# A change to a kernel

A Trainium2 kernel in raw Bass. Each change is traced through the code before it is run; then its result is given, and at the end why.

## The inputs

From the reference program:

~~~python
kernel_name = 'mk_decoder_postln_d1_seqx_r4_9bbc1a'
~~~

The reference program's inputs, by name, type and shape:

~~~text
x: float32 [8, 256, 512]
ctx_512: float32 [8, 256, 128]
L0_attn_Wq: float32 [512, 512]
L0_attn_Wk: float32 [512, 128]
L0_attn_Wv: float32 [512, 128]
L0_attn_Wo: float32 [512, 512]
L0_xattn_Wq: float32 [512, 512]
L0_xattn_Wkv_expand: float32 [1024, 128]
L0_xattn_Wout: float32 [512, 512]
L0_ffn_amp_w: float32 [512, 512]
L0_ffn_amp_b: float32 [512]
L0_ffn_ph_w: float32 [512, 512]
L0_ffn_ph_b: float32 [512]
L0_ffn_ent_w: float32 [2, 512, 2048]
L0_ffn_ent_b: float32 [2, 2048]
L0_ffn_ent_pw: float32 [2, 2048, 512]
L0_ffn_ent_pb: float32 [2, 512]
L0_ffn_path_w: float32 [2, 2, 512, 512]
L0_ffn_path_b: float32 [2, 2, 512]
L0_ffn_phase: float32 [2, 2, 512]
L0_ffn_ln3_g: float32 [2, 512]
L0_ffn_ln3_b: float32 [2, 512]
L0_ffn_ln4_g: float32 [2, 512]
L0_ffn_ln4_b: float32 [2, 512]
~~~

## The kernel

This version passes the check below. Parts that the changes do not touch are left out, as marked.

~~~python
from contextlib import ExitStack
import concourse.bass as bass
from concourse import mybir
F32 = mybir.dt.float32
F32R = mybir.dt.float32r
BF16 = mybir.dt.bfloat16
ALU = mybir.AluOpType
ACT = mybir.ActivationFunctionType
AX = mybir.AxisListType
P = 128
B, S, D = 8, 256, 512
L = 128
NH, HD = 16, 32
NKV = 4
KT = D // P
TT = S // P
# ... lines 17 to 21 left out
BT = 4
# ... lines 23 to 30 left out
KV = NKV * HD
OFF_K = 0
OFF_V = OFF_K + KT * KV
OFF_Q = OFF_V + KT * KV
OFF_WO = OFF_Q + KT * D
W_ATT = OFF_WO + KT * D
OFF_CKV, OFF_CQ, OFF_COUT = 0, OFF_Q, OFF_WO
# ... lines 38 to 41 left out
class Plan:
    def __init__(self, full, drained, s_hi=None):
        self.full, self.drained = full + [s_hi], drained + [None]
        self.base = [1] * len(self.full)
        self.count = [0] * len(self.full)
        self.per = [0] * len(self.full)
        self.at = {}
        self.ring = 0
    def after(self, it=0):
        p = Plan(self.full[:-1], self.drained[:-1], self.full[-1])
# ... lines 52 to 55 left out
        self.per = list(self.count)
# ... lines 57 to 59 left out
        self.at[name] = (bank, self.count[bank])
    def take_hi(self, name):
        self.take(("hi", name), len(self.full) - 1)
    def bank(self, name):
        return self.at[name][0]
    def value(self, it, name):
        bank, k = self.at[name]
        return it * self.per[bank] + (self.base[bank] + k)
    def begin(self, eng):
        for sem in self.full + self.drained:
            if sem is not None:
                eng.sem_inc(sem, 1)
class Banks:
    def __init__(self, eng, plan, it):
        self.eng, self.plan, self.it = eng, plan, it
    def wait_free(self, name):
        self.eng.wait_ge(self.plan.drained[self.plan.bank(name)], self.plan.value(self.it, name) - 1)
    def wait_full(self, name):
        self.eng.wait_ge(self.plan.full[self.plan.bank(name)], self.plan.value(self.it, name))
    def wait_hi(self, name):
        self.wait_full(("hi", name))
    def wait_drained(self, name):
        self.eng.wait_ge(self.plan.drained[self.plan.bank(name)], self.plan.value(self.it, name))
    def filled(self, name, ins):
        ins.then_inc(self.plan.full[self.plan.bank(name)], 1)
    def drain(self, name, ins):
        ins.then_inc(self.plan.drained[self.plan.bank(name)], 1)
def wait_alone(eng, sem, value, s_passed):
    eng.wait_ge(sem, value)
    eng.sem_inc(s_passed, 1)
def split_products(t, out, lhs, rhs, kts, first=True, last=True):
# ... lines 91 to 95 left out
def build(nc, A):
    with ExitStack() as whole:
        def sem(name):
            return whole.enter_context(nc.semaphore(name))
        def sb(ctx, name, shape, dt=F32):
            return ctx.enter_context(nc.sbuf_tensor(name, shape, dt))
        banks = [whole.enter_context(nc.psum_tensor(f"bank{i}", [P, 512], F32)) for i in range(8)]
# ... lines 103 to 107 left out
        s_const, s_passed = sem("s_const"), sem("s_passed")
        with ExitStack() as ctx:
            attention_phase(nc, ctx, sb, sem, A, banks, zone, zone_raw, xb0, ident, s_const, s_passed)
        with ExitStack() as ctx:
            ffn_phase(nc, ctx, sb, sem, A, banks, zone, xb0, ident, s_passed)
class Turn:
    def __init__(self, before, own, after, base, r=None, stride=0):
        self.before, self.own, self.after = before, own, after
        self.base, self.r, self.stride = base, r, stride
        self.par = base % 2
        self.unit, self.units = 0, 0
    def lin(self, per, off=0):
        const = per * self.base + off
        return const if self.r is None else self.r * (per * self.stride) + const
    def groups(self, first, per=1, off=0):
        return self.lin(per * NG, per * (first + 1) + off)
    def steps(self):
        return NG if self.own else 2
    def copied_by_scalar(self):
        return (0,) if self.own == "self" else (0, 1)
    def scored(self, i):
        return self.own is not None
    def turned(self, i):
        return i > 0 if self.before is None else (self.own is not None or i == 0)
    def closed(self, i):
        return i > 1 if self.before is None else (self.own is not None or i < 2)
    def group_kind(self, i):
        return self.own if i >= 0 else self.before
    def fillers(self, i):
        own, after = self.own, self.after
# ... lines 138 to 154 stand in the diff
            out[0] += [U, U, ("cq", 2), U]
            if wo == "wo":
                out[1] += [U, ("cq", 3), U, ("wo", 0), ("cv", 0), ("cv", 1), ("x1t", 0), U, ("x1t", 1)]
                out[2] += [U, ("wo", 1), ("ck", 0), U, ("cq", 0)]
                out[3] += [U, U, ("cq", 1), ("ck", 1)]
            else:
                out[1] += [U, ("cq", 3), U, ("cv", 0), ("cv", 1), ("x1t", 0), ("x1t", 1)]
                out[2] += [U, ("wout", 0), ("ck", 0), U, ("cq", 0)]
                out[3] += [U, ("wout", 1), U, ("cq", 1), ("ck", 1)]
        elif own == "cross":
# ... lines 165 to 171 left out
        n = self.unit
        for j, slot in enumerate(out):
            told = []
            for name in slot:
                if name != U:
                    told.append(name)
                    continue
                told.append(("fu", n))
                row = {1: n // 4 * 2 + 3, 3: n // 4 * 2 + 4}.get(n % 4, NL * ET)
                if row < NL * ET:
                    told.append(("sp", row))
                n += 1
# ... lines 184 to 241 stand in the diff
    RR = 3
    raw = sb(ctx, "raw", [P, RR, 2, D])
    GR = 2 * RR
    gate_raw = raw[:, :, :, :].rearrange("p k z d -> p (k z) d")
    xT_raw = raw[:, 1, :, :].rearrange("p z (k s) -> p (z k) s", s=S)
    bias_sum = sb(ctx, "bias_sum", [P, D])
# ... lines 248 to 250 left out
    xT = sb(ctx, "xT", [P, 2, 2, KT, S], F32R)
    ctx_raw = sb(ctx, "ctx_raw", [P, S])
    ctxT = sb(ctx, "ctxT", [P, 2, S], F32R)
    stage = sb(ctx, "stage", [P, HG, 2, S], F32R)
    kstage = sb(ctx, "kstage", [P, 2, 2 * S], F32R)
    K3 = 3 * HD
    q3 = sb(ctx, "q3", [P, NG, HG, S], F32R)
    k3 = sb(ctx, "k3", [P, NG // 2, HG, 2, S], F32R)
    sv = sb(ctx, "sv", [P, 2, TT, KV])
    bias_sums = [bias_sum[:, :], sv[:, :, :, :].rearrange("p b t k -> p (b t k)")]
    cv = sb(ctx, "cv", [P, TT, D])
    PW = S // 2 + S
    UNITS = "ABC"
# ... lines 264 to 269 left out
    rT = sb(ctx, "rT", [P, 2, S])
# ... lines 271 to 278 left out
    mask = sb(ctx, "mask", [P, S])
# ... lines 280 to 288 left out
    s_xT, s_ctx, s_x, s_x1 = sem("s_xT"), sem("s_ctx"), sem("s_x"), sem("s_x1")
    s_xo = sem("s_xo")
    s_x0, s_xh, s_xs = sem("s_x0"), sem("s_xh"), sem("s_xs")
    s_ch, s_cs = sem("s_ch"), sem("s_cs")
    s_qst = [sem(f"s_qst{i}") for i in range(HG)]
    s_kst = sem("s_kst")
    s_S, s_max, s_exp, s_T = sem("s_S"), sem("s_max"), sem("s_exp"), sem("s_T")
    s_cp = [sem(f"s_cp{u}") for u in "ABC"]
    s_rden, s_wide = sem("s_rden"), sem("s_wide_r")
    s_O, s_rT, s_o = sem("s_O"), sem("s_rT"), sem("s_o")
# ... lines 299 to 305 stand in the diff
        pr.count(pro.at, pro.hi_at, name)
    first = Turn(None, "self", "self", 0)
    selfs = [Turn("self", "self", "self", 1), Turn("self", "self", "self", 2)]
    last_self = Turn("self", "self", "cross", B - 1)
    first_cross = Turn("self", "cross", "cross", B)
    crosses = [Turn("cross", "cross", "cross", n) for n in range(B + 1, 2 * B - 1)]
    last_cross = Turn("cross", "cross", None, 2 * B - 1)
    flush = Turn("cross", None, None, 2 * B)
    ROUNDS = (B - 2) // 2
    unit_at, unit_turn = 0, {}
    for ts in ([first], selfs, [last_self], [first_cross], *([t] for t in crosses), [last_cross], [flush]):
        for t in ts:
            if len(ts) == 2:
                t.r, t.rounds, t.stride = 0, ROUNDS, 2
            t.unit = unit_at
            t.fillers(0)
            unit_at += t.units
            for i in range(t.steps()):
                unit_turn.update({name[1]: t for name in t.fillers(i) if name[0] == "fu"})
        pr.turn(ts)
    assert unit_at == 2 * ET * NL
    def every_turn(eng, body):
# ... lines 328 to 338 left out
    U = len(UNITS)
# ... lines 340 to 370 left out
    with nc.Block() as block:
        @block.sync
        def _(q):
            xT_of = A["xT"].rearrange("(k p) (b s) -> b p k s", p=P, b=B)
            ctx_of = A["ctxT"].rearrange("p (b s) -> b p s", b=B)
            x_of, x1_of, x2_of = (A[n].rearrange("b (t p) d -> b p t d", p=P) for n in ("x", "x1", "x2"))
            def load_weights(n):
                k = w_raw[n].shape[1] // A[n].shape[1]
                q.dma_start(w_raw[n].rearrange("p (k n) -> p k n", k=k), A[n].rearrange("(k p) n -> p k n", p=P)).then_inc(s_wraw[n], 16)
# ... lines 380 to 386 left out
            def load_row(row):
# ... lines 388 to 391 left out
                for z, n in enumerate(("ent_wT", "ent_pw")):
                    q.dma_start(raw[:, row % RR, z, :], A[n][l, kt * P:(kt + 1) * P, :]).then_inc(s_fraw[row % RR], 16)
            def load_gate(g):
# ... lines 395 to 400 left out
                q.dma_start(gate_raw[:, g % GR, :], A["gate_w"][w, c * P:(c + 1) * P, :]).then_inc(s_graw[g % GR], 16)
            def sum_out(t, n):
# ... lines 403 to 405 left out
                q.dma_start(A["fd"][l, 0][:, m, :], acc[:, m, :]).then_inc(s_fd[m], 16)
                if m == KT - 1:
                    wait_alone(q, s_fb, ET * (l + 1), s_passed)
                    q.dma_start(A["fd"][l, 0][:, KT, :], bias_sums[l]).then_inc(s_fd[KT], 16)
            def path_index(t):
                return t.par, (t.base // 2 if t.r is None else t.r + t.base // 2)
            def load_path(t):
                wait_alone(q, s_pst, t.lin(16), s_passed)
                l, k = path_index(t)
                q.dma_start(pair, A["path_w"][l][k]).then_inc(s_pw, 16)
            def store_path(t):
                wait_alone(q, s_pc, t.lin(1, 1), s_passed)
                l, k = path_index(t)
                q.dma_start(A["fd"][l, 1].rearrange("p k d -> k p d")[k], pair[:, 0, :]).then_inc(s_pst, 16)
            q.dma_start(xT_raw, xT_of[0]).then_inc(s_xT, 16)
            q.dma_start(wave16, A["phase"]).then_inc(s_phase, 16)
# ... lines 422 to 424 left out
            def store(t):
                wait_alone(q, s_norm, t.lin(TT), s_passed)
                to = x1_of[t.lin(1, -1)] if t.before == "self" else x2_of[t.lin(1, -1 - B)]
                q.dma_start(to, xres[:, :, :]).then_inc(s_xo, 16)
                wait_alone(q, s_xo, t.lin(16), s_passed)
            def stack_q(t, name, n):
# ... lines 431 to 433 left out
                if n.base > 0:
                    wait_alone(q, s_S, n.lin(U * NG, U * (i + 1 - NG)), s_passed)
                for row, part in enumerate((0, 1, 0)):
                    q.dma_start(q3[row:K3:3, i, :, :].bitcast(F32), stage[:, i, part, :].bitcast(F32)).then_inc(s_qst[i], 16)
            def stack_k(t, name, n):
# ... lines 439 to 441 left out
                if kind == "sk" and n.base > 1:
                    wait_alone(q, s_S, n.lin(U * NG, -U * NG), s_passed)
                if kind == "ck":
                    wait_alone(q, s_S, n.lin(U * NG, U * (2 * i + 2 - NG)), s_passed)
                for row, part in enumerate((0, 0, 1)):
                    rows = slice(row, K3, 3)
                    if kind == "sk":
                        q.dma_start(k3[rows, n.par, :, 1, :].bitcast(F32), kstage[:, part, 0:S].bitcast(F32)).then_inc(s_kst, 16)
# ... lines 450 to 453 left out
            def stack(t, name):
# ... lines 455 to 457 left out
                elif name[0] in ("sq", "cq"):
# ... lines 459 to 461 left out
            def body(t):
                if t is first:
                    wait_alone(q, s_xs, 1, s_passed)
                    q.dma_start(xT_raw, xT_of[1]).then_inc(s_xT, 16)
                if t is last_self:
# ... lines 467 to 470 left out
                if t in (first_cross, crosses[0]):
                    if t is first_cross:
                        pr.wait_full(q, last_self, ("x1t", TT - 1))
                        q.sem_inc(s_passed, 1)
                    else:
                        wait_alone(q, s_wlo, C_OUTPUTS, s_passed)
                    q.dma_start(x1b[:, :, :], x1_of[t.lin(1, 1 - B)]).then_inc(s_x1, 16)
                if t.own == "cross" and t.after == "cross":
# ... lines 479 to 487 stand in the diff
                    if i == 0 and t is first:
                        load_weights("w_o")
                        q.dma_start(ctx_raw[:, :], ctx_of[0]).then_inc(s_ctx, 16)
                        q.dma_start(eb[:, :].rearrange("p (l k) -> p l k", l=NL), A["ent_b"].rearrange("l p k -> p l k")).then_inc(s_eb, 16)
                        wait_alone(q, s_mod, MOD_LINKS, s_passed)
                        q.dma_start(A["mod"].rearrange("(n p) -> n p", p=P), wave16).then_inc(s_modst, 16)
                    if i == 1 and t is first:
                        wait_alone(q, s_modst, 16, s_passed)
                        q.dma_start(modb, A["mod"].partition_broadcast(P).rearrange("p (n d) -> p n d", d=D)).then_inc(s_modb, 16)
                        q.dma_start(pair, A["path_w"][0][0]).then_inc(s_pw, 16)
                    if i == 2 and t is first:
                        load_piece(0)
                        load_piece(1)
                        q.dma_start(acc[:, :, :], A["path_b"].rearrange("l w d -> (l w d)").partition_broadcast(P).rearrange("p (n d) -> p n d", d=D)).then_inc(s_pb, 16)
                    if i == 1 and t.own == "self" and t.after == "self" and t is not first:
                        load_path(t)
                    if t is last_self and i == 0:
# ... lines 505 to 508 left out
                    if t is last_self and i == 1:
                        for l in range(NL):
                            wait_alone(q, s_pbm, 2 * l + 2, s_passed)
                            q.dma_start(A["fd"][l, 1][:, KT, :], acc[:, NP * l, :]).then_inc(s_pbst, 16)
                        wait_alone(q, s_xs, B, s_passed)
                        for row in range(RR - 1):
                            load_row(row)
                    if t is first_cross and i in (1, 2):
                        if i == 1:
                            pr.wait_full(q, t, ("x1t", TT - 1))
# ... lines 519 to 521 left out
                    if t in crosses[:-1] and i == 2:
                        pr.wait_full(q, t, ("x1t", TT - 1))
                        q.sem_inc(s_passed, 1)
                        q.dma_start(x1b[:, :, :], x1_of[t.lin(1, 2 - B)]).then_inc(s_x1, 16)
# ... lines 526 to 528 left out
                    if t is last_cross and i == 1:
                        for m in range(KT):
                            wait_alone(q, s_fd[m], 16 * NL, s_passed)
                        q.dma_start(acc[:, :, :], A["x2"].rearrange("(n b) (t p) d -> n p (b t) d", p=P, b=BT // TT)[0]).then_inc(s_xb0, 16)
                for i in range(t.steps()):
                    for name in t.fillers(i):
                        if name[0] == "sp":
                            if name[1] == 0:
                                store_path(t)
                                wait_alone(q, s_pst, 16 * B, s_passed)
# ... lines 539 to 555 left out
        def _(g):
# ... lines 557 to 564 left out
            def split(hi, lo, raw, s_h, s_l, n, parts=1):
# ... lines 566 to 573 left out
            HALF = D // 2
            halves = (slice(0, HALF), slice(HALF, D))
            def body(t):
# ... lines 577 to 581 left out
                def split_output(i):
                    n = t.groups(i)
                    wait_alone(g, s_o, n, s_passed)
                    par = t.par if i >= 0 else 1 - t.par
                    split(oT[:, par, 0, i % NG, :], oT[:, par, 1, i % NG, :], o32[:, i % 2, :], s_oh, s_os, n)
                def split_x():
                    wait_alone(g, s_xT, t.lin(16, 32), s_passed)
                    split(xT[:, 1 - t.par, 0, :, :], xT[:, 1 - t.par, 1, :, :], xT_raw, s_xh, s_xs, t.lin(1, 1), parts=KT)
                def split_ctx():
# ... lines 591 to 593 left out
                    wait_alone(g, s_ctx, t.lin(16, 32 - 16 * B), s_passed)
# ... lines 595 to 608 left out
                def gate_lo(n):
                    g.wait_ge(s_ghi, n + 1)
                    for k in range(2):
                        at, of = slice(n * D + k * HALF, n * D + (k + 1) * HALF), halves[k]
                        ins = g.tensor_tensor(gates[:, 1, at], gate_raw[:, n % GR, of], gates[:, 0, at].bitcast(F32), ALU.subtract)
                    ins.then_inc(s_glo, 1)
                def path():
                    n = t.lin(1)
                    wait_alone(g, s_pw, t.lin(16, 16), s_passed)
                    if t is first:
                        g.wait_ge(s_modb, 16)
                    for w in range(NP):
                        for c in halves:
                            ins = g.tensor_tensor(pair[:, w, c], pair[:, w, c], modb[:, NP * t.par + w, c], ALU.mult)
                    ins.then_inc(s_pm, 1)
                    wait_alone(g, s_pm, t.lin(1, 1), s_passed)
# ... lines 625 to 637 left out
                for i in range(t.steps()):
                    if t.turned(i):
                        copies(i - 1)
                    if t.closed(i):
                        split_output(i - 2)
                    if t.own == "self" and i == (2 if t is last_self else 3):
# ... lines 644 to 650 stand in the diff
                            rstd_of(name)
                        elif name[0] == "sp":
                            row_lo(name[1])
                        elif name[0] == "gs":
                            gate_lo(name[1])
                    if i == 1 and t.after == "cross":
# ... lines 657 to 659 left out
        def _(s):
            def weights(first, last):
                for n in range(first, last):
# ... lines 663 to 665 left out
                    else:
                        m = n - OUTPUTS
                        off, (src, s_home, value) = CROSS_PIECES[m][2], piece_home(m)
                        s.wait_ge(s_home, value)
                    s.activation(W[:, 0, off:off + D], src, ACT.Copy).then_inc(s_whi, 1)
            def hi(t, name, out, scale=1.0):
                pr.wait_full(s, t, name)
                src = pr.tile(t, name, banks)[:, 0:512 if len(out.shape) == 3 else out.shape[1]]
                if len(out.shape) == 3:
                    src = src.rearrange("p (k s) -> p k s", k=KT)
                s.activation(out, src, ACT.Copy, scale=scale).then_inc(pr.s_hi, 1)
            def values(t, name, out):
                pr.wait_full(s, t, name)
                pr.drain(t, name, s.activation(out, pr.tile(t, name, banks)[:, 0:out.shape[1]], ACT.Copy))
            def projection(t, name):
                kind, i = name
                if kind in ("sq", "cq"):
                    uses = t.lin(LOADS, LOADS if i < 2 else 0)
# ... lines 684 to 686 left out
                elif kind == "sk":
                    if t.base >= 0:
                        s.wait_ge(s_kst, t.lin(LOADS, LOADS))
                    hi(t, name, kstage[:, 0, 0:S])
                elif kind == "ck":
                    s.wait_ge(s_kst, t.lin(2 * LOADS, LOADS * (B + i) - 2 * LOADS * (B - 1)))
# ... lines 693 to 700 stand in the diff
                    row_hi(i)
                elif kind == "gs":
                    if i == 0:
                        pr.wait_full(s, unit_turn[unit_at - 1], ("fu", unit_at - 1))
                    s.wait_ge(s_graw[i % GR], 16 * (i // GR + 1))
                    s.activation(gates[:, 0, i * D:(i + 1) * D], gate_raw[:, i % GR, :], ACT.Copy).then_inc(s_ghi, 1)
            def row_hi(row):
                if row == 0:
                    s.wait_ge(s_wlo, OUTPUTS)
                if row == 2:
                    s.wait_ge(s_wlo, OUTPUTS + PARKED)
                    s.wait_ge(s_pc, B)
# ... lines 713 to 716 left out
                s.activation(tiles[:, row % 4, 0, :, :], raw[:, row % RR, :, :], ACT.Copy).then_inc(s_fhi, 1)
            s.wait_ge(s_mod, MOD_LINKS - 1)
            s.activation(wave16, wave16, ACT.Sin).then_inc(s_sin, 1)
            s.wait_ge(s_xT, 16)
            s.activation(xT[:, 0, 0, :, :], xT_raw, ACT.Copy).then_inc(s_x0, 1)
            weights(0, QUERIES)
# ... lines 723 to 729 stand in the diff
                            s.wait_ge(s_T, t.groups(i - 2, U, u + 1))
                        s.wait_ge(s_max, t.groups(i - 1, U, u + 1))
                        heads = range(HG) if u == 0 else range(2 * (u - 1), 2 * u)
                        width, qt = (P, 0) if u == 0 else (S, 1)
                        for c, j in enumerate(heads):
                            ins = s.activation(prob[:, u, c * width:(c + 1) * width], banks[u][:, c * width:(c + 1) * width], ACT.Exp,
                                               scale=-1.0, bias=nmax[:, i % 2, qt, j:j + 1], accum_out=den[:, i % 2, qt, j:j + 1])
                        ins.then_inc(s_exp, 1)
                    def copy(u):
                        s.wait_ge(s_T, t.groups(i - 2, U, u + 1))
                        bank = banks[T_BANKS[(U * (i - 1) + u) % 2]]
                        if u == 0:
                            if t.closed(i):
                                s.wait_ge(s_O, t.groups(i - 2))
                            out, src = probT[:, :, 0:P], bank[:, :].rearrange("p (j q) -> p j q", j=HG)
                        else:
                            out, src = probT[:, 2 * (u - 1):2 * u, P:PW], bank[:, :].rearrange("p (j q) -> p j q", j=2)
                        s.activation(out, src, ACT.Copy).then_inc(s_cp[u], 1)
                    for u in range(U):
                        if u in t.copied_by_scalar() and t.turned(i):
# ... lines 750 to 761 stand in the diff
                    for name in t.fillers(i):
                        projection(t, name)
                    if t is first_cross and i == 2:
                        pr.wait_full(s, t, ("wo", TT - 1))
                    weights(*split_at(t, i, False))
            every_turn(s, body)
        @block.vector
        def _(v):
            def weights(first, last):
                for n in range(first, last):
# ... lines 772 to 777 left out
            def lo(t, name, hi, out, scale=1.0):
                pr.wait_hi(v, t, name)
                src = pr.tile(t, name, banks)[:, 0:512 if len(out.shape) == 3 else out.shape[1]]
                if len(out.shape) == 3:
                    src = src.rearrange("p (k s) -> p k s", k=KT)
                pr.drain(t, name, v.scalar_tensor_tensor(out, src, scale, hi.bitcast(F32), ALU.mult, ALU.subtract))
            def projection(t, name):
                kind, i = name
                if kind in ("sq", "cq"):
                    lo(t, name, stage[:, i, 0, :], stage[:, i, 1, :], SCALE)
                elif kind == "sk":
                    lo(t, name, kstage[:, 0, 0:S], kstage[:, 1, 0:S])
                elif kind == "ck":
                    lo(t, name, kstage[:, 0, :], kstage[:, 1, :])
# ... lines 792 to 797 stand in the diff
                    add_unit(t, name)
            def row_bias(row):
                l, kt = divmod(row, ET)
                if row == 0:
                    v.wait_ge(s_eb, 16)
# ... lines 803 to 810 left out
            def add_unit(t, name):
# ... lines 812 to 823 left out
                pr.drain(t, name, ins)
# ... lines 825 to 842 left out
            v.tensor_tensor(xT[:, 0, 1, :, :], xT_raw, xT[:, 0, 0, :, :].bitcast(F32), ALU.subtract).then_inc(s_xs, 1)
# ... lines 844 to 847 left out
            def body(t):
                def maxima(i, u):
                    wait_alone(v, s_S, t.groups(i - 1, U, u + 1), s_passed)
                    width, qt = (P, 0) if u == 0 else (S, 1)
                    for c, j in enumerate(range(HG) if u == 0 else range(2 * (u - 1), 2 * u)):
                        scored = banks[u][:, c * width:(c + 1) * width]
                        ins = v.tensor_tensor_reduce(scored, scored, mask[:, S - width:S], scale=-1.0, scalar=3e38, op0=ALU.add, op1=ALU.min,
                                                     accum_out=nmax[:, i % 2, qt, j:j + 1])
                    ins.then_inc(s_max, 1)
                def probT_tile(i, u):
                    v.wait_ge(s_T, t.groups(i - 1, U, u + 1))
                    bank = banks[T_BANKS[(U * i + u) % 2]]
                    v.tensor_copy(probT[:, 2 * (u - 1):2 * u, P:PW], bank[:, :].rearrange("p (j q) -> p j q", j=2)).then_inc(s_cp[u], 1)
                def reciprocals(i):
                    v.wait_ge(s_exp, t.groups(i, U))
# ... lines 863 to 869 stand in the diff
                    v.tensor_tensor(o32[:, i % 2, :], bank[:, 0:S], rT[:, i % 2, :], ALU.mult).then_inc(s_o, 1)
                def step(i):
                    for u in range(U):
                        if t.scored(i):
# ... lines 874 to 880 stand in the diff
                def add_and_measure(name):
                    kind, i = name
                    n = t.lin(TT, i + 1 - TT)
                    pr.wait_full(v, t, name)
                    v.wait_ge(s_x, t.lin(16))
                    ins = v.tensor_tensor(xres[:, i, :], pr.tile(t, name, banks)[:, :], xres[:, i, :], ALU.add)
                    pr.drain(t, name, ins)
# ... lines 888 to 896 left out
                for i in range(t.steps()):
# ... lines 898 to 902 left out
                    for name in t.fillers(i):
                        if name[0] in ("wo", "wout"):
# ... lines 905 to 907 left out
                        elif name[0] != "gs":
                            projection(t, name)
                    if ready and i == t.steps() - 1:
                        normalise(*ready)
                    weights(*split_at(t, i, False))
            every_turn(v, body)
# ... lines 914 to 931 stand in the diff
                                                  lambda h, c: weight(off, h, c, 0, D), range(KT)))
            def fused(t, name):
                n = name[1]
# ... lines 935 to 941 stand in the diff
                                     lambda h, k: tiles[:, (row + k) % 4, h, 1, :], range(2), last=not starts)
                if starts:
                    ins = t_.matmul(bank[:, cols], ident[:, :], ident[:, :], start=False, stop=True, skip_group_check=True)
                pr.filled(t, name, ins)
            def projection(t, name):
                kind, i = name
                tok, own, nxt = slice(i * P, (i + 1) * P), t.par, 1 - t.par
                if kind == "sk":
                    t_.wait_ge(s_xs, t.lin(1, 2))
                    feature_major(t, name, lambda h, c: W[:, h, OFF_K + c * KV:OFF_K + (c + 1) * KV], lambda h, c: xT[:, nxt, h, c, :], range(KT))
                elif kind == "sv":
                    token_major(t, name, lambda h, c: xT[:, own, h, c, tok], lambda h, c: W[:, h, OFF_V + c * KV:OFF_V + (c + 1) * KV], range(KT), KV)
                elif kind in ("sq", "cq"):
                    par, off = nxt if i < 2 else own, OFF_Q if kind == "sq" else OFF_CQ
                    if kind == "cq" and i == 0:
                        for u in range(TT):
                            pr.wait_drained(t_, t, ("x1t", u))
                    feature_major(t, name, lambda h, c: weight(off, h, c, i * P, P), lambda h, c: xT[:, par, h, c, :], range(KT))
# ... lines 960 to 966 stand in the diff
                    pr.filled(t, name, ins)
                elif kind == "cv":
                    token_major(t, name, lambda h, c: ctxT[:, h, tok], lambda h, c: weight(OFF_CKV, h, 1, 0, D), [0], D)
                elif kind == "fu":
                    fused(t, name)
                elif kind == "wo":
                    project_out(t, name, OFF_WO)
                elif kind == "wout":
                    project_out(t, name, OFF_COUT)
# ... lines 976 to 982 stand in the diff
            t_.wait_ge(s_xs, 1)
            for name in PROLOGUE:
                t_.wait_ge(s_wlo, KEYS if name[0] == "sk" else QUERIES)
                projection(pro, name)
            t_.wait_ge(s_wlo, VALUES)
            t_.wait_ge(s_const, 5)
            def body(t):
                def stacked(i):
                    t_.wait_ge(s_qst[i], t.lin(LOADS, LOADS))
                    if t.own == "self":
                        g = 2 * t.par + 1
                        if i == 0:
                            t_.wait_ge(s_kst, t.lin(LOADS, LOADS))
                    else:
                        g = i
                        if i % 2 == 0:
                            t_.wait_ge(s_kst, t.lin(2 * LOADS, LOADS * (B + i // 2 + 1) - 2 * LOADS * B))
                    return k3[0:K3, g // 2, :, g % 2, :], q3[0:K3, i, :, :]
                def scores(i, u, kh, qh):
                    bank = banks[u]
                    if t.turned(i):
                        t_.wait_ge(s_exp, t.groups(i - 2, U, u + 1))
                    width, at = (P, 0) if u == 0 else (S, P)
                    heads = list(range(HG) if u == 0 else range(2 * (u - 1), 2 * u))
                    for c, j in enumerate(heads):
                        ins = t_.matmul(bank[:, c * width:(c + 1) * width], qh[:, j, at:at + P], kh[:, j, 0:width], start=c == 0, stop=c == len(heads) - 1, skip_group_check=True)
                    ins.then_inc(s_S, 1)
                def transposes(i, u):
                    t_.wait_ge(s_exp, t.groups(i - 1, U, u + 1))
                    if u == 2:
# ... lines 1013 to 1018 stand in the diff
                    ins.then_inc(s_T, 1)
                def outputs(i):
                    n = t.groups(i)
                    bank = banks[O_BANK]
                    g = i % NG
                    own = t.group_kind(i)
                    par = t.par if i >= 0 else 1 - t.par
                    for u in range(U):
                        t_.wait_ge(s_cp[u], n)
                    if t.before or i > 0:
                        t_.wait_ge(s_o, t.groups(i - 1))
                    if i == 0:
                        for u in range(TT):
                            pr.wait_drained(t_, t, ("sv" if own == "self" else "cv", u))
                    for kt in range(2):
                        for j in range(HG):
                            v_ = cv[:, kt, HD * (HG * g + j):HD * (HG * g + j + 1)] if own == "cross" else sv[:, par, kt, HD * j:HD * (j + 1)]
                            t_.matmul(bank[HD * j:HD * (j + 1), kt * P:S], v_, probT[:, j, kt * S:S + kt * P],
# ... lines 1037 to 1040 left out
                    ins.then_inc(s_O, 1)
                for i in range(t.steps()):
# ... lines 1043 to 1051 left out
                    for name in t.fillers(i):
# ... lines 1053 to 1056 left out
                        if name in (("wo", 0), ("wout", 0)):
                            t_.wait_ge(s_wlo, OUTPUTS if name[0] == "wo" else C_OUTPUTS)
# ... lines 1059 to 1076 left out
def ffn_phase(nc, ctx, sb, sem, A, banks, zone, xb0, ident, s_passed):
# ... lines 1078 to 1084 left out
    xT = sb(ctx, "x2T", [P, 2, KT, BT * P], F32R)
# ... lines 1086 to 1122 left out
    full = [sem(f"s3_full{i}") for i in range(8)]
    drained = [sem(f"s3_drained{i}") for i in range(8)]
# ... lines 1125 to 1127 left out
    plan_pro = Plan(full, drained)
# ... lines 1129 to 1147 left out
    with nc.Block() as block:
        @block.sync
        def _(q):
            x2_of = A["x2"].rearrange("(n b) (t p) d -> n p (b t) d", p=P, b=BT // TT)
            q.dma_start(cols[:, :], A["cols"]).then_inc(s_cols, 16)
            def load_stage(n):
                q.dma_start(stage_raw[n], A["fd"][n // 2, n % 2][:, 0:KT, :]).then_inc(s_wraw[n], 16)
            load_stage(0)
            load_stage(1)
            for l in range(NL):
                q.dma_start(sums[:, l, :], A["fd"][l, 0][:, KT, :]).then_inc(s_sums, 16)
                q.dma_start(bias[:, 2 * l + 1, :], A["fd"][l, 1][:, KT, :]).then_inc(s_pbias, 16)
            q.dma_start(ent_bias, A["ent_pb"].rearrange("l d -> (l d)").partition_broadcast(P).rearrange("p (l d) -> p l d", l=NL)).then_inc(s_sums, 16)
            load_stage(2)
            load_stage(3)
            q.dma_start(lng[:, :], A["ln_g"].partition_broadcast(P)).then_inc(s_ln, 16)
            q.dma_start(lnb[:, :], A["ln_b"].partition_broadcast(P)).then_inc(s_ln, 16)
# ... lines 1165 to 1178 left out
        def _(g):
# ... lines 1180 to 1186 left out
            for l in range(NL):
                g.wait_ge(s_wraw[2 * l + 1], 16)
                for c in range(KT):
                    own = stage_raw[2 * l + 1][:, c, c * P:(c + 1) * P]
                    g.tensor_tensor(own, own, ident[:, :], ALU.add).then_inc(s_id, 1)
# ... lines 1192 to 1229 left out
        def _(s):
            s.preload_act_table_set("silu_and_others")
            s.wait_ge(s_c, 4)
            def stage_hi(n):
# ... lines 1234 to 1236 left out
                for c in range(KT):
                    at = (n * KT + c) * D
                    s.activation(W[:, 0, at:at + D], stage_raw[n][:, c, :], ACT.Copy).then_inc(s_whi, 1)
            def x2T_hi(k, i):
                k.wait_full(("xt", i))
                bank = banks[k.plan.bank(("xt", i))][:, :].rearrange("p (k s) -> p k s", k=KT)
                s.activation(xT[:, 0, :, i * P:(i + 1) * P], bank, ACT.Copy).then_inc(s_hi, 1)
            def gates(k, block):
# ... lines 1245 to 1247 left out
                for m in range(KT):
# ... lines 1249 to 1252 left out
                    k.drain(("ph", m), s.activation(wave[:, m % 2, :], banks[k.plan.bank(("ph", m))][:, :], ACT.Tanh, bias=cols[:, KT + m:KT + m + 1]))
# ... lines 1254 to 1258 left out
                    k.drain(("amp", m), s.activation(amp[:, m % 2, :], banks[k.plan.bank(("amp", m))][:, :], ACT.Tanh, bias=half_ampb[:, m:m + 1], scale=0.5))
                    s.wait_ge(s_h0, n)
                    s.activation(hT[:, 0, m, :], wave[:, m % 2, :], ACT.Copy, scale=SQRT_HALF).then_inc(s_h0hi, 1)
# ... lines 1262 to 1270 left out
            def body(b, plan, last):
                k = Banks(s, plan, 0)
                def hT_of(u):
# ... lines 1274 to 1280 left out
                    k.drain(("tr", u), ins)
                    k.wait_drained(("tr", u))
                    i = u % BT
                    s.activation(hT[:, 0, :, i * P:(i + 1) * P], ht[:, u % HT, :, :], ACT.Copy).then_inc(s_hhi, 1)
# ... lines 1285 to 1293 left out
        def _(v):
            def x2T_lo(k, i, n):
                v.wait_ge(s_hi, n)
                bank = banks[k.plan.bank(("xt", i))][:, :].rearrange("p (k s) -> p k s", k=KT)
                k.drain(("xt", i), v.tensor_tensor(xT[:, 1, :, i * P:(i + 1) * P], bank, xT[:, 0, :, i * P:(i + 1) * P].bitcast(F32), ALU.subtract))
# ... lines 1299 to 1305 left out
            def stage_lo(n):
                for c in range(KT):
                    at = (n * KT + c) * D
                    v.wait_ge(s_whi, n * KT + c + 1)
                    v.tensor_tensor(W[:, 1, at:at + D], stage_raw[n][:, c, :], W[:, 0, at:at + D].bitcast(F32), ALU.subtract).then_inc(s_wlo, 1)
# ... lines 1311 to 1315 left out
            for m in range(KT):
# ... lines 1317 to 1319 left out
                if m == 1:
                    v.wait_ge(s_sums, 16 * (NL + 1))
                    for l in range(NL):
                        k.wait_full(("eb", l))
                        k.drain(("eb", l), v.tensor_tensor(bias[:, 2 * l, :], banks[plan_pro.bank(("eb", l))][:, :], ent_bias[:, l, :], ALU.add))
# ... lines 1325 to 1330 left out
            def body(b, plan, last):
# ... lines 1332 to 1341 left out
                def unit(u):
# ... lines 1343 to 1346 left out
                    k.drain(("mm", u), v.tensor_tensor(y[:, i, :], banks[plan.bank(("mm", u))][:, :], bias[:, s_, :], ALU.add))
# ... lines 1348 to 1447 left out
def layout(inputs):
# ... lines 1449 to 1455 left out
    wo = a["attn_Wo"].reshape(NKV, NH // NKV, HD, D).transpose(1, 0, 2, 3).reshape(D, D)
# ... lines 1457 to 1481 left out
def kernel(**inputs):
# ... lines 1483 to 1486 left out
    A = {n: nc.dram_tensor(f"in_{n}", v.shape, mybir.dt.from_np(v.dtype), kind="ExternalInput").ap() for n, v in arrays.items()}
    A["out"] = nc.dram_tensor("out", (B, S, D), F32, kind="ExternalOutput").ap()
    for n, shape in (("x1", (B, S, D)), ("x2", (B, S, D)), ("fd", (NL, 2, P, KT + 1, D)), ("mod", (NL * NP * D,))):
        A[n] = nc.dram_tensor(n, shape, F32, kind="Internal").ap()
# ... lines 1491 to 1493 left out
~~~

## The check

Each version is built for the chip and then run in the instruction-level simulator with its race detector on. The run must end, and the outputs must be finite and agree with the reference within bounds. A version can fail by a data race, a semaphore race, a deadlock, NaN or inf, wrong values, a read of memory that it has not written, or a refusal by the build. The simulator fills memory that was never written with NaN and refuses most reads of bytes that still belong to an earlier tile. The race detector takes semaphore waits and drains, with what follows from them, as order. Queue order serves between TensorE's matmuls and transposes, except in the row-tile case below; on another engine it does not order a compute instruction's write after an earlier compute instruction's read, whatever the distance. It also counts as data races, when nothing orders them, two engines on one PSUM bank and 32-partition quadrant, reads included; two matmuls from different row tiles of one tiling mode into one bank and quadrant; and two Pool instructions in which different Q7 cores both read or both write the same 16 partitions, the cores being counted from each operand's start partition. A wait on an engine's compute instruction covers its earlier compute instructions. Most reads of SBUF or PSUM bytes last written under another tensor's name are refused, padding included.

## Change 1, to the kernel above

~~~diff
--- before.py
+++ after.py
@@ -138,17 +138,17 @@
         wo = {"self": "wo", "cross": "wout", None: None}[self.before]
         U, out = ("fu", None), [[], [], [], []]
         if own == "self":
-            out[0] += [("sv", 0), ("sq", 2), ("sv", 1)]
+            out[0] += [("sv", 0), ("sv", 1), ("sq", 2)]
             out[1] += [("sq", 3)]
-            if wo:
-                out[1] += [(wo, 0)]
             if after == "self":
-                out[2] += [("sk", 0), ("sq", 0)]
+                out[1 if wo else 2] += [("sk", 0)]
                 if wo:
+                    out[2] += [(wo, 0)]
                     out[3] += [(wo, 1)]
+                out[2] += [("sq", 0)]
                 out[3] += [("sq", 1)]
             else:
-                out[1] += [("x1t", 0), ("x1t", 1)]
+                out[1] += [("x1t", 0), ("x1t", 1), ("wo", 0)]
                 out[2] += [("ck", 0), ("cq", 0), ("sp", 0), ("sp", 1)]
                 out[3] += [("wo", 1), ("cq", 1), ("ck", 1), ("sp", 2)]
         elif own == "cross" and after:
@@ -184,58 +184,78 @@
             out[j] = told
         self.units = n - self.unit
         return out[i]
+    def borrowed(self, i, j, n):
+        if n < 3 or not self.own:
+            return None
+        unit = {2 if self.own == "self" and i == 0 else 1: 1, 3 if n > 3 else -1: 2}.get(j)
+        return None if unit is None else T_BANKS[(UNITS_OF_STEP * i + unit) % 2]
+    def tile_unit(self, name):
+        return next(u for u in (1, 2) if R_BANKS[self.at[name][0]] == T_BANKS[(UNITS_OF_STEP * self.slot[name] + u) % 2])
     def products(self):
         return [item for i in range(self.steps()) for item in self.fillers(i) if item[0] not in NO_PRODUCT]
 NO_PRODUCT = ("sp", "gs")
+UNITS_OF_STEP = 3
 PROLOGUE = [("sk", 0), ("sq", 0), ("sq", 1)]
 SPLIT = ("sk", "sq", "ck", "cq", "x1t")
 STACKED = ("sk", "sq", "ck", "cq")
 P_BANKS = (3, 4)
 T_BANKS, O_BANK = (5, 6), 7
+R_BANKS = P_BANKS + T_BANKS
 class Products:
     def __init__(self, full, drained, s_hi):
         self.full, self.drained, self.s_hi = full, drained, s_hi
-        self.made, self.split = 0, 0
+        self.made, self.split, self.turns_taken = [0, 0, 0, 0], 0, 0
     def turn(self, turns):
         rounds = 1 if turns[0].r is None else turns[0].rounds
-        made, split = self.made, self.split
+        made, split, taken = list(self.made), self.split, self.turns_taken
         for t in turns:
-            t.at, t.hi_at = {}, {}
-            for name in t.products():
-                self.count(t.at, t.hi_at, name)
-        per, per_hi = self.made - made, self.split - split
-        assert rounds == 1 or per % 2 == 0
+            t.at, t.hi_at, t.slot, t.past = {}, {}, {}, []
+            for i in range(t.steps()):
+                t.past.append(list(self.made))
+                names = [name for name in t.fillers(i) if name[0] not in NO_PRODUCT]
+                for j, name in enumerate(names):
+                    t.slot[name] = i
+                    self.count(t.at, t.hi_at, name, t.borrowed(i, j, len(names)))
+        per, per_hi = [a - b for a, b in zip(self.made, made)], self.split - split
+        assert rounds == 1 or (self.turns_taken - taken) % 2 == 0
         for t in turns:
             t.per, t.per_hi = per, per_hi
-        self.made, self.split = made + rounds * per, split + rounds * per_hi
-    def count(self, at, hi_at, name):
-        at[name] = self.made
-        self.made += 1
+        self.made, self.split = [a + rounds * b for a, b in zip(made, per)], split + rounds * per_hi
+    def count(self, at, hi_at, name, bank=None):
+        if bank is None:
+            bank = P_BANKS[self.turns_taken % 2]
+            self.turns_taken += 1
+        n = R_BANKS.index(bank)
+        self.made[n] += 1
+        at[name] = n, self.made[n]
         if name[0] in SPLIT:
             self.split += 1
             hi_at[name] = self.split
-    def bank(self, t, name):
-        return t.at[name] % 2
     def value(self, t, name):
-        n = t.at[name] // 2 + 1
-        return n if t.r is None else t.r * (t.per // 2) + n
+        bank, n = t.at[name]
+        return n if t.r is None else t.r * t.per[bank] + n
     def tile(self, t, name, banks):
-        return banks[P_BANKS[self.bank(t, name)]]
+        return banks[R_BANKS[t.at[name][0]]]
     def wait_free(self, eng, t, name):
-        if t.at[name] >= 2:
-            n = t.at[name] // 2
-            eng.wait_ge(self.drained[self.bank(t, name)], n if t.r is None else t.r * (t.per // 2) + n)
+        bank, n = t.at[name]
+        if n > 1:
+            eng.wait_ge(self.drained[bank], n - 1 if t.r is None else t.r * t.per[bank] + n - 1)
+    def wait_past(self, eng, t, i, bank):
+        n = R_BANKS.index(bank)
+        past = t.past[i][n]
+        if past > 0:
+            eng.wait_ge(self.drained[n], past if t.r is None else t.r * t.per[n] + past)
     def wait_full(self, eng, t, name):
-        eng.wait_ge(self.full[self.bank(t, name)], self.value(t, name))
+        eng.wait_ge(self.full[t.at[name][0]], self.value(t, name))
     def wait_hi(self, eng, t, name):
         n = t.hi_at[name]
         eng.wait_ge(self.s_hi, n if t.r is None else t.r * t.per_hi + n)
     def wait_drained(self, eng, t, name):
-        eng.wait_ge(self.drained[self.bank(t, name)], self.value(t, name))
+        eng.wait_ge(self.drained[t.at[name][0]], self.value(t, name))
     def filled(self, t, name, ins):
-        ins.then_inc(self.full[self.bank(t, name)], 1)
+        ins.then_inc(self.full[t.at[name][0]], 1)
     def drain(self, t, name, ins):
-        ins.then_inc(self.drained[self.bank(t, name)], 1)
+        ins.then_inc(self.drained[t.at[name][0]], 1)
 LOADS = 3 * 16
 def attention_phase(nc, ctx, sb, sem, A, banks, zone, zone_raw, acc, ident, s_const, s_passed):
     W = sb(ctx, "w_att", [P, 2, W_ATT], F32R)
@@ -299,7 +319,7 @@
     s_oh, s_os = sem("s_oh"), sem("s_os")
     s_bn, s_agg = sem("s_bn"), sem("s_agg")
     s_var, s_rstd, s_norm = sem("s_var"), sem("s_rstd"), sem("s_norm")
-    pr = Products([sem("s1_full0"), sem("s1_full1")], [sem("s1_drained0"), sem("s1_drained1")], sem("s1_hi"))
+    pr = Products([sem(f"s1_full{i}") for i in range(4)], [sem(f"s1_drained{i}") for i in range(4)], sem("s1_hi"))
     pro = Turn(None, None, "self", -1)
     pro.at, pro.hi_at = {}, {}
     for name in PROLOGUE:
@@ -479,9 +499,6 @@
                     wait_alone(q, s_cs, t.lin(1, 1 - B), s_passed)
                     q.dma_start(ctx_raw[:, :], ctx_of[t.lin(1, 1 - B)]).then_inc(s_ctx, 16)
                 def between(i):
-                    if i == 0 and t.after == "self" and t is not first:
-                        wait_alone(q, s_xs, t.lin(1, 1), s_passed)
-                        q.dma_start(xT_raw, xT_of[t.lin(1, 1)]).then_inc(s_xT, 16)
                     if i == 0 and t.before:
                         src = x_of[t.lin(1, -1)] if t.before == "self" else x1_of[t.lin(1, -1 - B)]
                         q.dma_start(xres[:, :, :], src).then_inc(s_x, 16)
@@ -644,7 +661,7 @@
                         path()
                     if t is last_self and i < NL:
                         path_bias(i)
-                    if i == 1 and t.after == "self":
+                    if i == (1 if t is first else 0) and t.after == "self":
                         split_x()
                     for name in t.fillers(i):
                         if name[0] in ("wo", "wout"):
@@ -693,8 +710,6 @@
                     hi(t, name, kstage[:, 0, :])
                 elif kind == "x1t":
                     hi(t, name, xT[:, 1 - t.par, 0, :, i * P:(i + 1) * P])
-                elif kind == "sv":
-                    values(t, name, sv[:, t.par, i, :])
                 elif kind == "cv":
                     values(t, name, cv[:, i, :])
                 elif kind == "sp":
@@ -723,7 +738,11 @@
             for name in PROLOGUE:
                 projection(pro, name)
             weights(QUERIES, VALUES)
+            xT_of = A["xT"].rearrange("(k p) (b s) -> b p k s", p=P, b=B)
             def body(t):
+                if t.after == "self" and t is not first:
+                    wait_alone(s, s_xs, t.lin(1, 1), s_passed)
+                    s.dma_start(xT_raw, xT_of[t.lin(1, 1)]).then_inc(s_xT, 16)
                 def step(i):
                     def exponentials(u):
                         if t.turned(i):
@@ -750,12 +769,6 @@
                             copy(u)
                         if t.scored(i):
                             exponentials(u)
-                        if u == 0 and t.closed(i):
-                            n = t.groups(i - 2)
-                            s.wait_ge(s_O, n)
-                            if t.before or i > 2:
-                                s.wait_ge(s_o, t.groups(i - 3))
-                            s.activation(rT[:, i % 2, :], banks[O_BANK][:, S:2 * S], ACT.Copy).then_inc(s_rT, 1)
                 for i in range(t.steps()):
                     step(i)
                     weights(*split_at(t, i, True))
@@ -792,6 +805,9 @@
                 elif kind == "x1t":
                     x1T = xT[:, 1 - t.par, :, :, i * P:(i + 1) * P]
                     lo(t, name, x1T[:, 0, :, :], x1T[:, 1, :, :])
+                elif kind == "sv":
+                    pr.wait_full(v, t, name)
+                    pr.drain(t, name, v.tensor_copy(sv[:, t.par, i, :], pr.tile(t, name, banks)[:, 0:KV]))
                 elif kind == "sp":
                     row_bias(i)
                 elif kind == "fu":
@@ -863,7 +879,9 @@
                     v.reciprocal(rden[:, i % 2, :, :], den[:, i % 2, :, :]).then_inc(s_rden, 1)
                 def output(i):
                     n = t.groups(i)
+                    v.wait_ge(s_O, n)
                     bank = banks[O_BANK]
+                    v.tensor_copy(rT[:, i % 2, :], bank[:, S:2 * S]).then_inc(s_rT, 1)
                     v.wait_ge(s_rT, n)
                     if t.before or i >= 2:
                         v.wait_ge(s_os, t.groups(i - 2))
@@ -874,7 +892,7 @@
                             maxima(i, u)
                         if u == 0 and t.turned(i):
                             reciprocals(i - 1)
-                        if u == 1 and t.closed(i):
+                        if u == 0 and t.closed(i):
                             output(i - 2)
                         if u not in t.copied_by_scalar() and t.turned(i):
                             probT_tile(i - 1, u)
@@ -914,18 +932,24 @@
             v.wait_ge(s_norm, B * 2 * TT)
         @block.tensor
         def _(t_):
+            def free(t, name):
+                pr.wait_free(t_, t, name)
+                if t.at[name][0] >= len(P_BANKS):
+                    i = t.slot[name]
+                    if t.before or i > 0:
+                        t_.wait_ge(s_cp[t.tile_unit(name)], t.groups(i - 1))
             def feature_major(t, name, w, src, kts, at=0):
-                pr.wait_free(t_, t, name)
+                free(t, name)
                 pr.filled(t, name, split_products(t_, pr.tile(t, name, banks)[:, 0:S], w, src, kts))
             def token_major(t, name, src, w, kts, width):
-                pr.wait_free(t_, t, name)
+                free(t, name)
                 pr.filled(t, name, split_products(t_, pr.tile(t, name, banks)[:, 0:width], src, w, kts))
             def weight(off, h, row, first_, n):
                 return W[:, h, off + row * D + first_:off + row * D + first_ + n]
             def project_out(t, name, off):
                 kind, i = name
                 par = 1 - t.par
-                pr.wait_free(t_, t, name)
+                free(t, name)
                 if i == 0:
                     t_.wait_ge(s_os, t.lin(NG))
                 pr.filled(t, name, split_products(t_, pr.tile(t, name, banks)[:, :], lambda h, c: oT[:, par, h, c, i * P:(i + 1) * P],
@@ -935,7 +959,7 @@
                 chunk, m = n // KT, n % KT
                 row, cols = 2 * chunk, slice(m * P, (m + 1) * P)
                 starts = chunk % (ET // 2) == 0
-                pr.wait_free(t_, t, name)
+                free(t, name)
                 t_.wait_ge(s_flo, row + 2)
                 bank = pr.tile(t, name, banks)
                 ins = split_products(t_, bank[:, :], lambda h, k: tiles[:, (row + k) % 4, h, 0, cols],
@@ -960,7 +984,7 @@
                 elif kind == "ck":
                     if i == 0:
                         t_.wait_ge(s_cs, t.lin(1, 2 - B))
-                    pr.wait_free(t_, t, name)
+                    free(t, name)
                     for g in (0, 1):
                         ins = split_products(t_, pr.tile(t, name, banks)[:, g * S:(g + 1) * S], lambda h, c: weight(OFF_CKV, h, 0, (2 * i + g) * P, P),
                                              lambda h, c: ctxT[:, h, :], [0], first=g == 0)
@@ -976,7 +1000,7 @@
                 elif kind == "x1t":
                     if i == 0:
                         t_.wait_ge(s_x1, t.lin(16, 32 - 16 * B))
-                    pr.wait_free(t_, t, name)
+                    free(t, name)
                     for c in range(KT):
                         ins = t_.transpose(pr.tile(t, name, banks)[:, c * P:(c + 1) * P], x1b[:, i, c * P:(c + 1) * P], ident[:, :])
                     pr.filled(t, name, ins)
@@ -1013,6 +1037,7 @@
                         t_.wait_ge(s_cp[0], t.groups(i))
                     elif t.before or i > 0:
                         t_.wait_ge(s_cp[u + 1], t.groups(i - 1))
+                        pr.wait_past(t_, t, i + 1, T_BANKS[(U * i + u) % 2])
                     bank = banks[T_BANKS[(U * i + u) % 2]]
                     for c in range(HG):
                         ins = t_.transpose(bank[:, c * P:(c + 1) * P], prob[:, u, c * P:(c + 1) * P], ident[:, :])
~~~

### Trace

1. The diff, in order.
   - `Turn.fillers`: reorders `sv`, `sq`, `sk`, `wo`, `x1t` in self turns.
   - `borrowed` and `tile_unit`: let some products use PSUM banks 5 and 6.
   - `Products`: four banks (3, 4, 5, 6), per-bank counts, `past` and `wait_past`.
   - Semaphores: four `s1_full` and four `s1_drained`.
   - The `xT_raw` load of later turns moves from the sync queue to the ScalarE queue. `split_x` moves from step 1 to step 0 after the first turn.
   - The `sv` drain moves from ScalarE to VectorE.
   - The `rT` copy moves from ScalarE to VectorE, and `output(i-2)` moves from u=1 to u=0.
   - TensorE: `free` replaces `wait_free`, and `transposes` gains `wait_past`.

2. Which products borrow? In a self turn step 0 has `sv0, sv1, sq2`, so n=3. The key for step 0 is `{2: 1, -1: 2}`, so j=2 (`sq2`) gets unit 1 and bank `T_BANKS[(3*0+1)%2]` = 6. The prologue and the two `sv` products use P_BANKS: `sk0` 3, `sq0` 4, `sq1` 3, `sv0` 4, `sv1` 3. In self turn 1 step 2 holds `wo0` and `sq0`, so n=2 and nothing is borrowed.

3. Are the per-bank counts sound inside the loop? Step 0 borrows once per self turn, and `turns_taken` parity over the loop body is asserted even. `at[name]` is `(n, self.made[n])`, counted from 1. `wait_free` asks for n-1, plus `t.r * t.per[bank]` in the loop. In `first`, `sq2` has n=1 on bank 6 and needs no product wait. In turn 1 it has n=2 and waits for drained 1. This closes between products, but it does not cover the transposes that use the same bank.

4. Does moving `rT` lose a wait? ScalarE's `s_o` wait is gone. VectorE now writes `rT[:, i % 2, :]` after `v.wait_ge(s_O, n)`. TensorE issues group i's output only after `t_.wait_ge(s_o, t.groups(i - 1))`, and that increment follows the VectorE read of group i-1 and therefore covers i-2. The write after read is closed. The read after write has its own `s_rT` wait. VectorE reads PSUM and writes fp32 SBUF, which is legal.

5. Can the earlier `output(i-2)` deadlock? It needs `s_O` for group i-2, hence the `s_cp` of step i-1 and `s_o` of group i-3, also from step i-1. ScalarE's `copy(0)` in step i already demands the same `s_O` before it increments `s_cp[0]`, and `transposes(i-1, 2)` demands that. TensorE therefore has to issue the output before that transpose. None of the printed waits on this path needs a later part of VectorE's step i, so no cycle shows.

6. The `xT_raw` load. The first turn still loads `xT_of[1]` on sync (`s_xT` 32). Turn 1 on ScalarE waits for `s_xs >= 2`, loads `xT_of[2]` and brings `s_xT` to 48. `split_x` waits for `t.lin(16, 32)` = 48. The loads are separated by `s_xs`, so their increments cannot mix. The Trainium skill's DMA page requires the full count, and these are full counts. The body of `split` is left out.

7. `sv` on VectorE: wait full, copy, drain. The output product waits through `wait_drained(("sv", u))` in its group 0, and that drain sits in step 0 while the output falls in step 2. This closes.

8. Bank 6 in the first turn. `sq2` is filled into bank 6 in step 0. ScalarE reads it in `hi`, then VectorE reads it in `lo` and drains it. In step 1 group 0 is transposed: `transposes(0, 1)` uses `T_BANKS[(3*0+1)%2]` = 6. What makes it wait for the drain? The new line `pr.wait_past(t_, t, i + 1, ...)` stands under `elif t.before or i > 0:`. Here `t.before` is None and i=0, so it is skipped. The remaining wait is `s_exp >= t.groups(-1, 3, 2)` = 2. ScalarE's exponential of unit 1 in step 0 meets that, and it comes before ScalarE's fillers, so it covers neither `hi` nor `lo` of `sq2`.

9. Could something printed in between order it? `scores(1, u)` waits for `s_exp` up to 3, again before the fillers. `stacked(1)` needs `s_qst[1]`, loaded from prologue product `sq1`, not `sq2`. The wait on `s_cp[0]` belongs to u=2 and would cover ScalarE's `hi` only, not VectorE's `lo`. Lines 1043 to 1051 and 1053 to 1056, which place the calls, are left out. No printed wait closes the pair of TensorE's transpose write and the VectorE or ScalarE read of bank 6. The Trainium skill's PSUM page calls such a meeting on one bank and quadrant a collision.

10. Does `free` guard the borrowed bank in later turns? For `sq2` in turn 1, slot 0 and bank 6, `tile_unit` tests `T_BANKS[(0+1)%2]` = 6 and returns 1, so TensorE waits for `s_cp[1] >= t.groups(-1)` = 4. Which transposes used bank 6 in that step? Step 0 works on group -1, bank `T_BANKS[(-3+u)%2]`: u=0 gives 6, u=1 gives 5, u=2 gives 6. The last reader of bank 6 is therefore the copy of unit 2, signalled by `s_cp[2]`. VectorE issues `probT_tile(-1, 2)` after the unit 1 copy, so `s_cp[1]` does not cover it. `tile_unit` counts with 3*slot, while the transposes count with 3*(slot-1), which is the opposite parity.

11. Does the hidden call order save step 10? If the filler follows `transposes(-1, 2)`, its matmul can write bank 6 while VectorE copies unit 2 out. If it precedes that transpose, the u=2 branch waits only for `s_cp[0]`, not for the drain of `sq2`. The waits of `sv0` and `sv1` concern banks 3 and 4 and older drains. Neither order is closed by printed lines.

12. Space and legality. `sq2` writes 256 fp32 columns in one bank, and the largest product writes 512, one bank exactly. No SBUF tensor is added, and the extra semaphores are few.

13. Weighing. Steps 4 to 7 close. Steps 8 to 9 and 10 to 11 are two unordered uses of bank 6: the first turn's unguarded transpose, and the borrowed product that waits for the wrong unit's copy. Both are missing orderings between TensorE writes and VectorE reads, so the race detector should object before any value is compared. The residual doubt is the unprinted TensorE step order. The forecast is a data race on a PSUM bank.

Verdict before the run: it fails with a data race (chance of passing: 13 in 100).

### Result

The version failed with a data race.

~~~text
PsumBankConflict: PSUM bank conflict (core 0): Activation READ(bank6) and the earlier PE WRITE(bank6) both use PSUM bank 6, partitions 0-31, and nothing orders them: the earlier instruction is PE instruction #94 and engine Activation is only synchronized with PE instructions through #80.
Prior Instruction I-5490 :  PE Matmult out=[dt.float32@bank6_set+384:[[512, 128], [1, 128]]] in=[dt.float32@ident_set:[[128, 128], [1, 128]], dt.float32@prob_set+896:[[1536, 128], [1, 128]]] start_tensor_calc=True stop_tensor_calc=True is_transpose=True tile_size=(128, 128) tile_position=(0, 0)  update:S[s_T]++1
Current Instruction I-1982 : ACT Activation wait:S[s1_full3]>=1 out=[dt.float32r@stage_set+1024:[[2048, 128], [1, 256]]] in=[dt.float32@bank6_set:[[512, 128], [1, 256]], 0, 0.1767766952966369, 0] func=ActivationFunctionType.Copy  update:S[s1_hi]++1
~~~

## Trying a fix

Steps 8 and 9 found it: PE #94 is the last transpose of `transposes(0, 1)`, and the Activation, waiting `s1_full3` >= 1, is the first turn's `sq2` hi read of bank 6, synchronized only through #80. Step 10's wrong copy wait in `tile_unit` is mended too.

~~~diff
--- before.py
+++ after.py
@@ -191,5 +191,5 @@
         return None if unit is None else T_BANKS[(UNITS_OF_STEP * i + unit) % 2]
     def tile_unit(self, name):
-        return next(u for u in (1, 2) if R_BANKS[self.at[name][0]] == T_BANKS[(UNITS_OF_STEP * self.slot[name] + u) % 2])
+        return next(u for u in (1, 2) if R_BANKS[self.at[name][0]] == T_BANKS[(UNITS_OF_STEP * (self.slot[name] - 1) + u) % 2])
     def products(self):
         return [item for i in range(self.steps()) for item in self.fillers(i) if item[0] not in NO_PRODUCT]
@@ -1038,5 +1038,5 @@
                     elif t.before or i > 0:
                         t_.wait_ge(s_cp[u + 1], t.groups(i - 1))
-                        pr.wait_past(t_, t, i + 1, T_BANKS[(U * i + u) % 2])
+                    pr.wait_past(t_, t, i + 1, T_BANKS[(U * i + u) % 2])
                     bank = banks[T_BANKS[(U * i + u) % 2]]
                     for c in range(HG):
~~~

The first turn's transpose now waits for `drained` 1 of bank 6, which VectorE's `lo` signals after ScalarE's `hi`. A borrowed product waits for the bank's last copy in its step. The drains belong to earlier steps, so they close no cycle. The new wait on `s_cp[2]` would deadlock only if a filler preceded the last transpose, which is unlikely from the printed loop. Left-out reuse waits remain the main doubt. Chance of passing: 80 in 100.

The patched version passed the check.

The run confirms the first-turn hunk: with the wait outside the branch, the reported pair is gone, though the patched version was not run on a chip. The `tile_unit` hunk was not run alone, and step 10's race was never reported, so that hunk is unproven. The patch cures the fault and keeps the borrowing. After the first turn `sq2` now waits for the unit 2 copy, which is the last use of its bank. At u=2 the wait repeats the one at u=0. That fillers follow the transposes was a guess at left-out lines; the pass bears it out for the borrowed `sq2`, since with the filler before the transpose TensorE would wait on `s_cp[2]` for a copy of a transpose it had not yet issued.

## Why change 1 failed

The deciding rule is the checker's PSUM-bank rule: two engines on one bank and quadrant need an order, reads included. Before the change no such wait was needed, because products used only banks 3 and 4 while the transposes used 5 and 6. The Trainium skill's PSUM page makes such an overlap a hardware error, and a transpose that finishes first destroys the Q values, so a chip can be harmed.

The trace in hindsight. Step 8 decided it, with the product, the bank, the unit and the skipped wait; step 9 closed the alternatives that are printed. Step 13 is too narrow where it says "missing orderings between TensorE writes and VectorE reads": VectorE's `lo` is unordered too, but the reported read is ScalarE's `hi`, which step 9 had included.

The runs settle the first-turn doubt of steps 8 and 9. They leave the race of steps 10 and 11 open, since left-out lines may hold a wait and no run tested it alone; the pass of the patched version only shows that step 11's first order of calls is the real one. Their arithmetic holds: group -1 puts units 0, 1, 2 on banks 6, 5, 6, while `tile_unit` answered 1 for bank 6. In the patched version `sq2` stays on bank 6 and `tile_unit` answers 2, that bank's last reader.

To carry over. When products borrow PSUM banks from another rotation, compute both bank formulas for the same group. Then check the first turn, where a first-use guard on the old rotation can also skip the new wait for the borrower's drain.
